# Step accounting of the vector engine's MLP loop in a hand-synchronised two-layer ViT tower

A Trainium2 kernel in raw Bass, reviewed for correctness before it was run.

## The reference

~~~python
import numpy as np
import jax
import jax.numpy as jnp
def _softmax(x, axis=-1):
    return jax.nn.softmax(x, axis=axis)
def _gelu(x):
    return jax.nn.gelu(x, approximate=True)
def _silu(x):
    return jax.nn.silu(x)
def _sigmoid(x):
    return jax.nn.sigmoid(x)
def _layernorm(x, axis=-1, eps=1e-05):
    m = jnp.mean(x, axis=axis, keepdims=True)
    v = jnp.var(x, axis=axis, keepdims=True)
    return (x - m) / jnp.sqrt(v + eps)
def _scatter_add(tgt, idx, src, axis=0):
    return tgt.at[idx].add(src)
def _segment_sum(src, seg, n):
    return jax.ops.segment_sum(src, seg, n)
kernel_name = 'mk_vit_tower_d2_tok_img1024_r4_13e01c'
def setup_inputs(seed: int=0):
    np.random.seed(seed)
    _w = jnp.asarray
    def _rec_inputs():
        import jax
        import jax.numpy as jnp
        _rk = jax.random.key(seed)
        x = -0.000222058 + 0.999998 * jax.random.normal(jax.random.fold_in(_rk, 1), (64, 3, 64, 64), jnp.float32)
        return x
    x = _rec_inputs()
    def _L0_tok_setup():
        import jax, jax.numpy as jnp
        import numpy as np
        IMG, PS, C, OUT = (64, 16, 3, 256)
        NP = IMG // PS
        IN_FEAT = C * PS * PS
        key = jax.random.key(seed)
        k1, k2, k3, k4 = jax.random.split(key, 4)
        x = jax.random.normal(k1, (128, C, IMG, IMG), dtype=jnp.float32)
        W = jax.random.normal(k2, (OUT, IN_FEAT), dtype=jnp.float32) / np.sqrt(IN_FEAT)
        b = jax.random.normal(k3, (OUT,), dtype=jnp.float32) * 0.01
        pos_emb = jax.random.normal(k4, (NP * NP, OUT), dtype=jnp.float32)
        return {'x': x, 'W': W, 'b': b, 'pos_emb': pos_emb}
    _L0_tok_all = _L0_tok_setup()
    _L0_tok_in = {k: v for k, v in _L0_tok_all.items() if k in ('W', 'b', 'pos_emb')}
    del _L0_tok_all
    def _L0_attn_setup():
        import jax, jax.numpy as jnp
        import numpy as np
        import math
        N_HEADS, D_HEAD, D_MODEL = (16, 64, 256)
        B, S = (4, 512)
        NEG_MASK = -100000.0
        key = jax.random.key(seed)
        ks = jax.random.split(key, 9)
        bound = math.sqrt(6.0 / (D_MODEL + D_HEAD))
        def w(k):
            return jax.random.uniform(k, (N_HEADS, D_MODEL, D_HEAD), jnp.float32, -bound, bound)
        return {'x': jax.random.normal(ks[0], (B, S, D_MODEL), jnp.float32), 'Q_w': w(ks[1]), 'Q_b': jnp.zeros((N_HEADS, D_HEAD), jnp.float32), 'K_w': w(ks[2]), 'K_b': jnp.zeros((N_HEADS, D_HEAD), jnp.float32), 'V_w': w(ks[3]), 'V_b': jnp.zeros((N_HEADS, D_HEAD), jnp.float32), 'O_w': jax.random.uniform(ks[4], (N_HEADS, D_HEAD, D_MODEL), jnp.float32, -bound, bound), 'O_b': jnp.zeros((D_MODEL,), jnp.float32)}
    _L0_attn_all = _L0_attn_setup()
    _L0_attn_in = {k: v for k, v in _L0_attn_all.items() if k in ('Q_w', 'Q_b', 'K_w', 'K_b', 'V_w', 'V_b', 'O_w', 'O_b')}
    del _L0_attn_all
    def _L0_ffn_setup():
        import jax, jax.numpy as jnp
        import numpy as np
        EXP_W, MAN_W = (4, 3)
        EXP_MAC, MAN_MAC = (5, 10)
        B, S, D = (8, 512, 256)
        H = 4 * D
        def float_quantize(x, exp, man):
            bias = 2 ** (exp - 1) - 1
            min_exp = 1 - bias
            max_val = (2.0 - 2.0 ** (-man)) * 2.0 ** bias
            ax = jnp.abs(x)
            e = jnp.floor(jnp.log2(jnp.where(ax > 0, ax, 1.0)))
            e = jnp.maximum(e, float(min_exp))
            scale = jnp.exp2(e - man)
            q = jnp.round(x / scale) * scale
            q = jnp.where(jnp.abs(q) > max_val, jnp.sign(x) * jnp.inf, q)
            return jnp.where(ax == 0, x, q)
        key = jax.random.key(seed)
        k = jax.random.split(key, 5)
        return {'x': jax.random.normal(k[0], (B, S, D), dtype=jnp.float32), 'w1': jax.random.normal(k[1], (H, D), dtype=jnp.float32) * 0.02, 'b1': jax.random.normal(k[2], (H,), dtype=jnp.float32) * 0.02, 'w2': jax.random.normal(k[3], (D, H), dtype=jnp.float32) * 0.02, 'b2': jax.random.normal(k[4], (D,), dtype=jnp.float32) * 0.02}
    _L0_ffn_all = _L0_ffn_setup()
    _L0_ffn_in = {k: v for k, v in _L0_ffn_all.items() if k in ('w1', 'b1', 'w2', 'b2')}
    del _L0_ffn_all
    def _L1_attn_setup():
        import jax, jax.numpy as jnp
        import numpy as np
        B, L, E, H, D = (4, 512, 256, 16, 64)
        def alibi_matrix(n, n_heads, causal=True):
            idx = jnp.arange(n, dtype=jnp.float32)
            dists = -jnp.abs(idx[None, :] - idx[:, None])
            slopes = 2.0 ** (-jnp.linspace(1.0, 8.0, n_heads, dtype=jnp.float32))
            alibi = slopes[:, None, None] * dists[None, :, :]
            if causal:
                causal_ok = idx[:, None] >= idx[None, :]
                alibi = jnp.where(causal_ok[None, :, :], alibi, -jnp.inf)
            return alibi[None]
        key = jax.random.key(seed)
        k1, k2, k3 = jax.random.split(key, 3)
        X = jax.random.normal(k1, (B, L, E), dtype=jnp.float32)
        s_in = 1.0 / np.sqrt(E)
        s_hd = 1.0 / np.sqrt(H * D)
        W_qkv = jax.random.uniform(k2, (E, H * 3 * D), jnp.float32, -s_in, s_in)
        b_qkv = jnp.zeros((H * 3 * D,), jnp.float32)
        W_out = jax.random.uniform(k3, (H * D, E), jnp.float32, -s_hd, s_hd)
        b_out = jnp.zeros((E,), jnp.float32)
        return {'X': X, 'W_qkv': W_qkv, 'b_qkv': b_qkv, 'W_out': W_out, 'b_out': b_out}
    _L1_attn_all = _L1_attn_setup()
    _L1_attn_in = {k: v for k, v in _L1_attn_all.items() if k in ('W_qkv', 'b_qkv', 'W_out', 'b_out')}
    del _L1_attn_all
    def _L1_ffn_setup():
        import jax, jax.numpy as jnp
        import numpy as np
        INT8_MAX = 127.0
        def _absmax_scale(x, axes):
            amax = jnp.max(jnp.abs(x), axis=axes, keepdims=True)
            return jnp.maximum(amax, 1e-12) / INT8_MAX
        key = jax.random.key(seed)
        k1, k2 = jax.random.split(key)
        lhs = jax.random.normal(k1, (4, 2048, 256), dtype=jnp.float32)
        rhs = jax.random.normal(k2, (256, 256), dtype=jnp.float32)
        return {'lhs': lhs, 'rhs': rhs}
    _L1_ffn_all = _L1_ffn_setup()
    _L1_ffn_in = {k: v for k, v in _L1_ffn_all.items() if k in ('rhs',)}
    del _L1_ffn_all
    return {'x': x, 'L0_tok_W': _L0_tok_in['W'], 'L0_tok_b': _L0_tok_in['b'], 'L0_tok_pos_emb': _L0_tok_in['pos_emb'], 'L0_attn_Q_w': _L0_attn_in['Q_w'], 'L0_attn_Q_b': _L0_attn_in['Q_b'], 'L0_attn_K_w': _L0_attn_in['K_w'], 'L0_attn_K_b': _L0_attn_in['K_b'], 'L0_attn_V_w': _L0_attn_in['V_w'], 'L0_attn_V_b': _L0_attn_in['V_b'], 'L0_attn_O_w': _L0_attn_in['O_w'], 'L0_attn_O_b': _L0_attn_in['O_b'], 'L0_ffn_w1': _L0_ffn_in['w1'], 'L0_ffn_b1': _L0_ffn_in['b1'], 'L0_ffn_w2': _L0_ffn_in['w2'], 'L0_ffn_b2': _L0_ffn_in['b2'], 'L1_attn_W_qkv': _L1_attn_in['W_qkv'], 'L1_attn_b_qkv': _L1_attn_in['b_qkv'], 'L1_attn_W_out': _L1_attn_in['W_out'], 'L1_attn_b_out': _L1_attn_in['b_out'], 'L1_ffn_rhs': _L1_ffn_in['rhs']}
def reference(x, L0_tok_W, L0_tok_b, L0_tok_pos_emb, L0_attn_Q_w, L0_attn_Q_b, L0_attn_K_w, L0_attn_K_b, L0_attn_V_w, L0_attn_V_b, L0_attn_O_w, L0_attn_O_b, L0_ffn_w1, L0_ffn_b1, L0_ffn_w2, L0_ffn_b2, L1_attn_W_qkv, L1_attn_b_qkv, L1_attn_W_out, L1_attn_b_out, L1_ffn_rhs):
    import jax
    import jax.numpy as jnp
    def _L0_tok_ref(x, W, b, pos_emb):
        import jax, jax.numpy as jnp
        import numpy as np
        IMG, PS, C, OUT = (64, 16, 3, 256)
        NP = IMG // PS
        IN_FEAT = C * PS * PS
        B = x.shape[0]
        p = x.reshape(B, C, NP, PS, NP, PS).transpose(0, 1, 2, 4, 3, 5)
        p = p.transpose(0, 2, 3, 1, 4, 5)
        p = p.reshape(B, NP * NP, IN_FEAT)
        out = jnp.einsum('bnf,of->bno', p, W) + b + pos_emb
        return out
    def _L0_attn_ref(x, Q_w, Q_b, K_w, K_b, V_w, V_b, O_w, O_b):
        import jax, jax.numpy as jnp
        import numpy as np
        import math
        N_HEADS, D_HEAD, D_MODEL = (16, 64, 256)
        B, S = (4, 512)
        NEG_MASK = -100000.0
        q = jnp.einsum('bpm,hmd->bphd', x, Q_w) + Q_b
        k = jnp.einsum('bpm,hmd->bphd', x, K_w) + K_b
        v = jnp.einsum('bpm,hmd->bphd', x, V_w) + V_b
        logits = jnp.einsum('bqhd,bkhd->bhqk', q, k) / math.sqrt(D_HEAD)
        s = logits.shape[-1]
        causal = jnp.triu(jnp.ones((s, s), dtype=bool), k=1)
        logits = jnp.where(causal, NEG_MASK, logits)
        scores = jax.nn.softmax(logits, axis=-1)
        attn = jnp.einsum('bhqk,bkhd->bqhd', scores, v)
        return jnp.einsum('bqhd,hdm->bqm', attn, O_w) + O_b
    def _L0_ffn_ref(x, w1, b1, w2, b2):
        import jax, jax.numpy as jnp
        import numpy as np
        EXP_W, MAN_W = (4, 3)
        EXP_MAC, MAN_MAC = (5, 10)
        B, S, D = (8, 512, 256)
        H = 4 * D
        def float_quantize(x, exp, man):
            bias = 2 ** (exp - 1) - 1
            min_exp = 1 - bias
            max_val = (2.0 - 2.0 ** (-man)) * 2.0 ** bias
            ax = jnp.abs(x)
            e = jnp.floor(jnp.log2(jnp.where(ax > 0, ax, 1.0)))
            e = jnp.maximum(e, float(min_exp))
            scale = jnp.exp2(e - man)
            q = jnp.round(x / scale) * scale
            q = jnp.where(jnp.abs(q) > max_val, jnp.sign(x) * jnp.inf, q)
            return jnp.where(ax == 0, x, q)
        h = jax.nn.relu(jnp.einsum('bsd,hd->bsh', x, w1) + b1)
        hq = float_quantize(h, EXP_W, MAN_W)
        wq = float_quantize(w2, EXP_W, MAN_W)
        bq = float_quantize(b2, EXP_MAC, MAN_MAC)
        out = jnp.einsum('bsh,dh->bsd', hq, wq) + bq
        out = float_quantize(out, EXP_MAC, MAN_MAC)
        return out
    def _L1_attn_ref(X, W_qkv, b_qkv, W_out, b_out):
        import jax, jax.numpy as jnp
        import numpy as np
        B, L, E, H, D = (4, 512, 256, 16, 64)
        def alibi_matrix(n, n_heads, causal=True):
            idx = jnp.arange(n, dtype=jnp.float32)
            dists = -jnp.abs(idx[None, :] - idx[:, None])
            slopes = 2.0 ** (-jnp.linspace(1.0, 8.0, n_heads, dtype=jnp.float32))
            alibi = slopes[:, None, None] * dists[None, :, :]
            if causal:
                causal_ok = idx[:, None] >= idx[None, :]
                alibi = jnp.where(causal_ok[None, :, :], alibi, -jnp.inf)
            return alibi[None]
        b, l, _ = X.shape
        qkv = X @ W_qkv + b_qkv
        qkv = qkv.reshape(b, l, H, 3, D)
        Q, K, V = (qkv[..., 0, :], qkv[..., 1, :], qkv[..., 2, :])
        scale = D ** 0.5
        alibi = alibi_matrix(l, H, causal=True)
        scores = jnp.einsum('bqhd,bkhd->bhqk', Q, K) / scale + alibi
        weights = jax.nn.softmax(scores, axis=-1)
        attn = jnp.einsum('bhqk,bkhd->bqhd', weights, V)
        attn = attn.reshape(b, l, H * D)
        return attn @ W_out + b_out
    def _L1_ffn_ref(lhs, rhs):
        import jax, jax.numpy as jnp
        import numpy as np
        INT8_MAX = 127.0
        def _absmax_scale(x, axes):
            amax = jnp.max(jnp.abs(x), axis=axes, keepdims=True)
            return jnp.maximum(amax, 1e-12) / INT8_MAX
        lhs_scale = _absmax_scale(lhs, (2,))
        rhs_scale = _absmax_scale(rhs, (0,))
        q_lhs = jnp.clip(jnp.round(lhs / lhs_scale), -INT8_MAX, INT8_MAX).astype(jnp.int8)
        q_rhs = jnp.clip(jnp.round(rhs / rhs_scale), -INT8_MAX, INT8_MAX).astype(jnp.int8)
        acc = jax.lax.dot_general(q_lhs, q_rhs, (((2,), (0,)), ((), ())), preferred_element_type=jnp.int32)
        return acc.astype(jnp.float32) * lhs_scale * rhs_scale
    h = _L0_tok_ref(x, L0_tok_W, L0_tok_b, L0_tok_pos_emb)
    h = h + _L0_attn_ref(_layernorm(h, axis=-1), L0_attn_Q_w, L0_attn_Q_b, L0_attn_K_w, L0_attn_K_b, L0_attn_V_w, L0_attn_V_b, L0_attn_O_w, L0_attn_O_b)
    h = h + _L0_ffn_ref(_layernorm(h, axis=-1), L0_ffn_w1, L0_ffn_b1, L0_ffn_w2, L0_ffn_b2)
    h = h + _L1_attn_ref(_layernorm(h, axis=-1), L1_attn_W_qkv, L1_attn_b_qkv, L1_attn_W_out, L1_attn_b_out)
    h = h + _L1_ffn_ref(_layernorm(h, axis=-1), L1_ffn_rhs)
    return h
_drawn_inputs = setup_inputs
def setup_inputs(seed=0):
    import zlib
    import numpy as np
    out = dict(_drawn_inputs(seed))
    spreads = {'L0_attn_Q_b': (0.0, 0.1),
     'L0_attn_K_b': (0.0, 0.8),
     'L0_attn_V_b': (0.0, 0.1),
     'L0_attn_O_b': (0.0, 0.1),
     'L1_attn_b_qkv': (0.0, 0.317),
     'L1_attn_b_out': (0.0, 0.1)}
    factors = {'L0_tok_b': 4.118, 'L0_ffn_b1': 7.534, 'L0_ffn_b2': 5.248}
    for name, (base, spread) in spreads.items():
        noise = np.random.default_rng([zlib.crc32(name.encode()), seed]).standard_normal(out[name].shape)
        drawn = base * np.exp(spread * noise) if base else spread * noise
        out[name] = jnp.asarray(drawn.astype(out[name].dtype))
    for name, factor in factors.items():
        out[name] = (out[name] * factor).astype(out[name].dtype)
    return out
~~~

## The kernel before

This version deadlocked:

~~~text
DeadlockException: Deadlock detected!
simulate(): machine quiescent with 38 timeline(s) still parked — deadlock:
  core 0 I-1557: parked on SemWait { wait: SyncWait { sync_type: semaphore, id: 100, ant_name: Some("act_full"), wait_mode: sem_ge_reg, wait_value: None, wait_reg: Some("Activation_tmp_1554") }, receive_overhead_ns: 8 }
  core 0 I-1559: parked on DeviceAcquire { device: Engine { engine: Activation, component: WAIT_STAGE }, role: OTHER, parts: DeviceParts { mask: 65535, mode: 0 } }
  core 0 I-2820: parked on SemWait { wait: SyncWait { sync_type: semaphore, id: 110, ant_name: Some("var_ready"), wait_mode: sem_ge_reg, wait_value: None, wait_reg: Some("Pool_tmp_163") }, receive_overhead_ns: 8 }
  core 0 I-2872: parked on SemWait { wait: SyncWait { sync_type: semaphore, id: 104, ant_name: Some("dve_step"), wait_mode: sem_ge_reg, wait_value: None, wait_reg: Some("DVE_tmp_2254") }, receive_overhead_ns: 11 }
  core 0 I-74: parked on SemWait { wait: SyncWait { sync_type: semaphore, id: 113, ant_name: Some("y_ready"), wait_mode: sem_ge_imm, wait_value: Some(2), wait_reg: None }, receive_overhead_ns: 0 }
  core 0 I-885: parked on DeviceAcquire { device: Engine { engine: PE, component: WAIT_STAGE }, role: OTHER, parts: DeviceParts { mask: 65535, mode: 0 } }
  core 0 I-885: parked on SemWait { wait: SyncWait { sync_type: semaphore, id: 103, ant_name: Some("dve_emptied"), wait_mode: sem_ge_reg, wait_value: None, wait_reg: Some("PE_tmp_882") }, receive_overhead_ns: 29 }
[cut]
~~~

~~~python
from contextlib import ExitStack
import numpy as np
import concourse.bass as bass
from concourse import mybir
ALU = mybir.AluOpType
ACT = mybir.ActivationFunctionType
AX = mybir.AxisListType
F32 = mybir.dt.float32
BF16 = mybir.dt.bfloat16
FP16 = mybir.dt.float16
FP8 = mybir.dt.float8e4
P = 128
IMAGES, PATCHES, D, HEADS, DH = 64, 16, 256, 16, 64
TOKENS = IMAGES * PATCHES
TILES = TOKENS // P
HALVES = 2
HT = TILES // HALVES
HALF = HT * P
KD = D // P
FEAT = 3 * 16 * 16
KF = FEAT // P
PAIRS = HEADS // 2
QUADS = HEADS // 4
HDIM = HEADS * DH
FFN = 4 * D
KH = FFN // P
WIN = 32
GROUPS = P // WIN
UNIT = 4 * HT
EPS = 1e-5
NEG_MASK = -100000.0
FAR = -3.0e38
INT8_MAX = 127.0
MAGIC = 1.5 * 2.0 ** 23
A_SETUP = 4
A_FIRST = HT
QK_AT = [0, 8, 14, 20]
V_AT = [4, 24]
T_AT = 28
AV_AT = [12, 18, 32, 34]
A_ATTN = 36
A_FFN = KH + HT
A_BASE = [A_SETUP + A_FIRST]
for uses in (A_ATTN, A_FFN, A_ATTN):
    A_BASE.append(A_BASE[-1] + HALVES * uses)
D_ATTN = PAIRS + HT // 2
D_OUT = HT // 2
D_BASE = [HALVES * D_OUT]
for uses in (D_ATTN, D_OUT, D_ATTN):
    D_BASE.append(D_BASE[-1] + HALVES * uses)
A_RING, D_RING = 4, 2
def build(nc, t):
    with ExitStack() as ctx:
        def sb(name, shape, dt=F32):
            return ctx.enter_context(nc.sbuf_tensor(name, shape, dt))
        def sem(name):
            return ctx.enter_context(nc.semaphore(name))
        patches = sb("patches", [P, KF, TOKENS])
        tok_w = sb("tok_w", [P, KF, D])
        tok_bias = sb("tok_bias", [P, D])
        pos = sb("pos", [P, D])
        wqkv = [sb(f"wqkv{l}", [P, KD, 3 * HDIM]) for l in range(2)]
        wo = [sb(f"wo{l}", [P, PAIRS, D]) for l in range(2)]
        bqkv = [sb(f"bqkv{l}", [P, 3 * PAIRS]) for l in range(2)]
        bq8 = [sb(f"bq8_{l}", [P, PAIRS]) for l in range(2)]
        bo = [sb(f"bo{l}", [P, D]) for l in range(2)]
        w1 = sb("w1", [P, KD, FFN])
        b1 = sb("b1", [P, KH])
        w2 = sb("w2", [P, KH, D])
        w2q = sb("w2q", [P, KH, D], FP8)
        b2 = sb("b2", [P, D])
        b2q = sb("b2q", [P, D], FP16)
        keep = sb("keep", [P, WIN])
        masked = sb("masked", [P, WIN])
        alibi = sb("alibi", [P, HEADS, WIN])
        ident = sb("ident", [P, P])
        identb = sb("identb", [P, P], BF16)
        ones = sb("ones", [P, P])
        h = sb("h", [P, TILES, D])
        xn = sb("xn", [P, HT, D])
        xt = sb("xt", [P, KD, HALF])
        qt = sb("qt", [P, 2, 2, HALF])
        kt = sb("kt", [P, 2, 2, HALF])
        v = sb("v", [P, 2, HT, HDIM // 2])
        ot = patches[:, 0:PAIRS * HALF // TOKENS, :].rearrange("p k (a n) -> p (k a) n", n=HALF)
        S = sb("S", [P, 2, UNIT, WIN])
        pt = sb("pt", [P, 2, UNIT, P])
        rowmax = sb("rowmax", [P, UNIT])
        rowsum = sb("rowsum", [P, UNIT])
        rinv = sb("rinv", [P, UNIT])
        hq = sb("hq", [P, KH, HALF], FP8)
        o16 = sb("o16", [P, 2, D], FP16)
        stats = sb("stats", [P, HT, 6])
        mv = sb("mv", [P, TILES, 2])
        veps = sb("veps", [P, HT])
        mhalf = sb("mhalf", [P, HT])
        rstd = sb("rstd", [P, TILES])
        rT = sb("rT", [P, KD, D])
        rmax = sb("rmax", [P, KD])
        rscale = sb("rscale", [P, KD])
        rrec = sb("rrec", [P, KD])
        rqT = sb("rqT", [P, KD, D], BF16)
        rdiag = sb("rdiag", [P, KD, P])
        rq = sb("rq", [P, KD, D], BF16)
        rsb = sb("rsb", [P, D])
        amax = sb("amax", [P, HT])
        tscale = sb("tscale", [P, HT])
        trec = sb("trec", [P, HT])
        xq = sb("xq", [P, HT, D], BF16)
        xqT = sb("xqT", [P, KD, HALF], BF16)
        scaled = sb("scaled", [P, 2, D])
        y = patches[:, KF - 1, :].rearrange("p (i d) -> p i d", d=D)
        abank = [ctx.enter_context(nc.psum_tensor(f"abank{i}", [P, 512], F32)) for i in range(A_RING)]
        dslot = [ctx.enter_context(nc.psum_tensor(f"dslot{i}", [P, 2, 512], F32)) for i in range(D_RING)]
        act_full = sem("act_full")
        act_emptied = sem("act_emptied")
        dve_full = sem("dve_full")
        dve_emptied = sem("dve_emptied")
        dve_step = sem("dve_step")
        shifted = sem("shifted")
        exped = sem("exped")
        pt_ready = sem("pt_ready")
        xn_ready = sem("xn_ready")
        xq_ready = sem("xq_ready")
        var_ready = sem("var_ready")
        rstd_ready = sem("rstd_ready")
        h_biased = sem("h_biased")
        y_ready = sem("y_ready")
        y_out = sem("y_out")
        pool_step = sem("pool_step")
        consts = sem("consts")
        setup = sem("setup")
        rq_ready = sem("rq_ready")
        tokb_ready = sem("tokb_ready")
        loaded = {}
        loads = [
            ("rT", rT[:, :, :], t["rT"]), ("tok_w", tok_w[:, :, :], t["tok_w"]),
            ("patches0", patches[:, :, 0:HALF], t["patches"][:, :, 0:HALF]),
            ("tok_bias", tok_bias[:, :], t["tok_bias"]), ("pos", pos[:, :], t["pos"]),
            ("patches1", patches[:, :, HALF:TOKENS], t["patches"][:, :, HALF:TOKENS]),
            ("bqkv0", bqkv[0][:, :], t["bqkv0"]), ("wqkv0", wqkv[0][:, :, :], t["wqkv0"]),
            ("keep", keep[:, :], t["keep"]), ("masked", masked[:, :], t["masked"]),
            ("bo0", bo[0][:, :], t["bo0"]), ("wo0", wo[0][:, :, :], t["wo0"]),
            ("w2", w2[:, :, :], t["w2"]), ("b2", b2[:, :], t["b2"]),
            ("w1", w1[:, :, :], t["w1"]), ("b1", b1[:, :], t["b1"]),
            ("bqkv1", bqkv[1][:, :], t["bqkv1"]), ("wqkv1", wqkv[1][:, :, :], t["wqkv1"]),
            ("alibi", alibi[:, :, :], t["alibi"]),
            ("bo1", bo[1][:, :], t["bo1"]), ("wo1", wo[1][:, :, :], t["wo1"]),
        ]
        for name, _, _ in loads:
            loaded[name] = sem("ld_" + name)
        block = ctx.enter_context(nc.Block())
        @block.sync
        def _(sp):
            for name, dst, src in loads:
                sp.dma_start(dst, src).then_inc(loaded[name], 16)
            out = t["out"].rearrange("(t p) d -> p t d", p=P)
            for i in range(TILES // 2):
                sp.wait_ge(y_ready, 2 * i + 2)
                at = (2 * i) % HT
                sp.dma_start(out[:, 2 * i:2 * i + 2, :], y[:, at:at + 2, :]).then_inc(y_out, 16)
            sp.wait_ge(y_out, 16 * (TILES // 2))
        @block.gpsimd
        def _(pool):
            pool.memset(ident[:, :], 0.0).then_inc(pool_step, 1)
            pool.wait_ge(pool_step, 1)
            pool.affine_select(out=ident[:, :], in_=ident[:, :], compare_op=ALU.not_equal, fill=1.0, base=0,
                               pattern=[[-1, P]], channel_multiplier=1).then_inc(pool_step, 1)
            pool.wait_ge(pool_step, 2)
            pool.tensor_copy(identb[:, :], ident[:, :]).then_inc(consts, 1)
            pool.memset(ones[:, :], 1.0).then_inc(consts, 1)
            pool.memset(mhalf[:, :], -0.5).then_inc(consts, 1)
            pool.memset(pt[:, 0, :, :], 0.0).then_inc(consts, 1)
            pool.memset(pt[:, 1, :, :], 0.0).then_inc(consts, 1)
            pool.wait_ge(loaded["tok_bias"], 16)
            pool.wait_ge(loaded["pos"], 16)
            pool.tensor_tensor(tok_bias[:, :], tok_bias[:, :], pos[:, :], ALU.add).then_inc(tokb_ready, 1)
            pool.wait_ge(consts, 3)
            def power(k, half):
                pool.wait_ge(var_ready, k + 1)
                pool.tensor_tensor(rstd[:, bass.ds(half * HT, HT)], veps[:, :], mhalf[:, :], ALU.pow)\
                    .then_inc(rstd_ready, 1)
            def attention(layer, stage):
                pool.wait_ge(loaded[f"bo{layer}"], 16)
                with pool.Fori(0, HALVES) as half:
                    pool.wait_ge(xn_ready, half + (2 * stage + 1))
                    for i in range(HT):
                        at = h[:, bass.ds(half * HT + i, 1), :]
                        last = pool.tensor_tensor(at, at, bo[layer][:, :].rearrange("p (a d) -> p a d", a=1),
                                                  ALU.add)
                    last.then_inc(h_biased, 1)
                    power(half + (2 * stage + 2), half)
            for half in range(HALVES):
                power(half, half)
            attention(0, 0)
            with pool.Fori(0, HALVES) as half:
                power(half + 4, half)
            attention(1, 2)
        @block.tensor
        def _(pe):
            def a_use(n, at):
                if not (isinstance(n, int) and n < A_RING):
                    pe.wait_ge(act_emptied, n + (1 - A_RING))
                return abank[at % A_RING]
            def d_use(n, at):
                if not (isinstance(n, int) and n < D_RING):
                    pe.wait_ge(dve_emptied, n + (1 - D_RING))
                return dslot[at % D_RING]
            def transposes(n, at):
                for i in range(HT):
                    bank = a_use(n + i, at + i)
                    for k in range(KD):
                        mm = pe.transpose(bank[:, k * P:(k + 1) * P], xn[:, i, k * P:(k + 1) * P], ident[:, :])
                    mm.then_inc(act_full, 1)
            pe.wait_ge(consts, 2)
            pe.wait_ge(rq_ready, 2)
            for k in range(KD):
                bank = a_use(k, k)[:, 0:D // 2].bitcast(BF16)
                for c in range(KD):
                    mm = pe.transpose(bank[:, c * P:(c + 1) * P], rqT[:, c, k * P:(k + 1) * P], identb[:, :])
                mm.then_inc(act_full, 1)
            for c in range(KD):
                pe.matmul(a_use(KD + c, KD + c)[:, 0:P], ones[:, :], rdiag[:, c, :], start=True, stop=True)\
                    .then_inc(act_full, 1)
            pe.wait_ge(loaded["tok_w"], 16)
            for half in range(HALVES):
                pe.wait_ge(loaded[f"patches{half}"], 16)
                for s in range(D_OUT):
                    slot = d_use(half * D_OUT + s, s)
                    for e in range(2):
                        i = half * HT + 2 * s + e
                        for k in range(KF):
                            mm = pe.matmul(slot[:, e, 0:D], patches[:, k, i * P:(i + 1) * P], tok_w[:, k, :],
                                           start=(k == 0), stop=(k == KF - 1))
                    mm.then_inc(dve_full, 1)
            pe.wait_ge(xn_ready, 1)
            transposes(A_SETUP, A_SETUP)
            def attention(layer, stage):
                pe.wait_ge(loaded[f"wqkv{layer}"], 16)
                pe.wait_ge(loaded[f"wo{layer}"], 16)
                w, wout = wqkv[layer], wo[layer]
                with pe.Fori(0, HALVES) as half:
                    a0 = half * A_ATTN + A_BASE[stage]
                    d0 = half * D_ATTN + D_BASE[stage]
                    def project_qk(q):
                        at = QK_AT[q]
                        for j in range(2):
                            for which in range(2):
                                bank = a_use(a0 + at, at)
                                col = which * HDIM + (2 * q + j) * P
                                for k in range(KD):
                                    mm = pe.matmul(bank[:, :], w[:, k, col:col + P], xt[:, k, :],
                                                   start=(k == 0), stop=(k == KD - 1))
                                mm.then_inc(act_full, 1)
                                at += 1
                    def project_v(c):
                        for i in range(HT):
                            at = V_AT[c] + i
                            bank = a_use(a0 + at, at)
                            col = 2 * HDIM + c * (HDIM // 2)
                            for k in range(KD):
                                mm = pe.matmul(bank[:, :], xt[:, k, i * P:(i + 1) * P],
                                               w[:, k, col:col + HDIM // 2], start=(k == 0), stop=(k == KD - 1))
                            mm.then_inc(act_full, 1)
                    def scores(q):
                        pe.wait_ge(act_emptied, a0 + (QK_AT[q] + 4))
                        for j in range(2):
                            slot = d_use(d0 + (2 * q + j), j)
                            for e in range(2):
                                lo = e * DH
                                for i in range(HT):
                                    cols = slice(i * P, (i + 1) * P)
                                    mm = pe.matmul(slot[:, e, cols], qt[lo:lo + DH, q % 2, j, cols],
                                                   kt[lo:lo + DH, q % 2, j, cols], start=True, stop=True)
                            mm.then_inc(dve_full, 1)
                    def attend(q):
                        pe.wait_ge(act_emptied, a0 + (V_AT[q // 2] + HT))
                        pe.wait_ge(pt_ready, half * QUADS + ((stage // 2) * HALVES * QUADS + q + 1))
                        for j in range(2):
                            at = AV_AT[q] + j
                            bank = a_use(a0 + at, at)
                            for e in range(2):
                                head = (4 * q + 2 * j + e) % (HEADS // 2)
                                for i in range(HT):
                                    mm = pe.matmul(bank[e * DH:(e + 1) * DH, i * P:(i + 1) * P],
                                                   v[:, q // 2, i, head * DH:(head + 1) * DH],
                                                   pt[:, q % 2, (2 * j + e) * HT + i, :], start=True, stop=True)
                            mm.then_inc(act_full, 1)
                    pe.wait_ge(act_emptied, a0)
                    project_qk(0)
                    project_v(0)
                    scores(0)
                    for q in range(1, QUADS):
                        project_qk(q)
                        scores(q)
                        if q < QUADS - 1:
                            attend(q - 1)
                    project_v(1)
                    pe.wait_ge(xn_ready, half + (2 * stage + 2))
                    transposes(a0 + T_AT, T_AT)
                    attend(2)
                    attend(3)
                    pe.wait_ge(act_emptied, a0 + A_ATTN)
                    for s in range(D_OUT):
                        slot = d_use(d0 + (PAIRS + s), s)
                        for e in range(2):
                            i = 2 * s + e
                            for k in range(PAIRS):
                                mm = pe.matmul(slot[:, e, 0:D], ot[:, k, i * P:(i + 1) * P], wout[:, k, :],
                                               start=(k == 0), stop=(k == PAIRS - 1))
                        mm.then_inc(dve_full, 1)
            def mlp(stage):
                pe.wait_ge(loaded["w1"], 16)
                pe.wait_ge(setup, 1)
                with pe.Fori(0, HALVES) as half:
                    a0 = half * A_FFN + A_BASE[stage]
                    d0 = half * D_OUT + D_BASE[stage]
                    pe.wait_ge(act_emptied, a0)
                    for f in range(KH):
                        bank = a_use(a0 + f, f)
                        for k in range(KD):
                            mm = pe.matmul(bank[:, :], w1[:, k, f * P:(f + 1) * P], xt[:, k, :],
                                           start=(k == 0), stop=(k == KD - 1))
                        mm.then_inc(act_full, 1)
                    pe.wait_ge(xn_ready, half + (2 * stage + 2))
                    transposes(a0 + KH, KH)
                    pe.wait_ge(act_emptied, a0 + KH)
                    for s in range(D_OUT):
                        slot = d_use(d0 + s, s)
                        for e in range(2):
                            i = 2 * s + e
                            for f in range(KH):
                                mm = pe.matmul(slot[:, e, 0:D], hq[:, f, i * P:(i + 1) * P], w2q[:, f, :],
                                               start=(f == 0), stop=(f == KH - 1))
                        mm.then_inc(dve_full, 1)
            attention(0, 0)
            mlp(1)
            attention(1, 2)
            for half in range(HALVES):
                a0 = A_BASE[3] + half * HT
                pe.wait_ge(xq_ready, half + 1)
                for i in range(HT):
                    bank = a_use(a0 + i, i)[:, 0:D // 2].bitcast(BF16)
                    for k in range(KD):
                        mm = pe.transpose(bank[:, k * P:(k + 1) * P], xq[:, i, k * P:(k + 1) * P], identb[:, :])
                    mm.then_inc(act_full, 1)
                for s in range(D_OUT):
                    slot = d_use(D_BASE[3] + half * D_OUT + s, s)
                    pe.wait_ge(act_emptied, a0 + 2 * s + 2)
                    for e in range(2):
                        i = 2 * s + e
                        for k in range(KD):
                            mm = pe.matmul(slot[:, e, 0:D], xqT[:, k, i * P:(i + 1) * P], rq[:, k, :],
                                           start=(k == 0), stop=(k == KD - 1))
                    mm.then_inc(dve_full, 1)
        @block.scalar
        def _(act):
            def empty(n, at, dst, func=ACT.Copy, cols=None, **kw):
                act.wait_ge(act_full, n + 1)
                src = abank[at % A_RING][:, :] if cols is None else cols(abank[at % A_RING])
                act.activation(dst, src, func, **kw).then_inc(act_emptied, 1)
            def empty_transposes(n, at):
                for i in range(HT):
                    empty(n + i, at + i, xt[:, :, i * P:(i + 1) * P],
                          cols=lambda bank: bank[:, 0:D].rearrange("p (k n) -> p k n", k=KD))
            for k in range(KD):
                empty(k, k, rq[:, k, :], cols=lambda bank: bank[:, 0:D // 2].bitcast(BF16))
            for c in range(KD):
                empty(KD + c, KD + c, rsb[:, c * P:(c + 1) * P], cols=lambda bank: bank[:, 0:P])
            empty_transposes(A_SETUP, A_SETUP)
            def attention(layer, stage):
                act.wait_ge(loaded[f"bqkv{layer}"], 16)
                act.wait_ge(setup, 2 + layer)
                with act.Fori(0, HALVES) as half:
                    a0 = half * A_ATTN + A_BASE[stage]
                    def empty_qk(q, j):
                        pair, at = 2 * q + j, QK_AT[q] + 2 * j
                        empty(a0 + at, at, qt[:, q % 2, j, :], ACT.Identity,
                              bias=bq8[layer][:, pair:pair + 1], scale=DH ** -0.5)
                        empty(a0 + (at + 1), at + 1, kt[:, q % 2, j, :], ACT.Identity,
                              bias=bqkv[layer][:, PAIRS + pair:PAIRS + pair + 1])
                    def empty_v(c):
                        for i in range(HT):
                            at = V_AT[c] + i
                            empty(a0 + at, at, v[:, c, i, :])
                    def exp(q):
                        act.wait_ge(shifted, half * QUADS + ((stage // 2) * HALVES * QUADS + q + 1))
                        act.activation(S[:, q % 2, :, :], S[:, q % 2, :, :], ACT.Exp).then_inc(exped, 1)
                    def empty_o(q):
                        for j in range(2):
                            pair, at = 2 * q + j, AV_AT[q] + j
                            empty(a0 + at, at, ot[:, pair, :], ACT.Identity,
                                  bias=bqkv[layer][:, 2 * PAIRS + pair:2 * PAIRS + pair + 1])
                    empty_qk(0, 0)
                    empty_qk(0, 1)
                    empty_v(0)
                    for q in range(1, QUADS):
                        empty_qk(q, 0)
                        exp(q - 1)
                        empty_qk(q, 1)
                        if q < QUADS - 1:
                            empty_o(q - 1)
                    empty_v(1)
                    exp(3)
                    empty_transposes(a0 + T_AT, T_AT)
                    empty_o(2)
                    empty_o(3)
            attention(0, 0)
            act.wait_ge(loaded["b1"], 16)
            with act.Fori(0, HALVES) as half:
                a0 = half * A_FFN + A_BASE[1]
                for f in range(KH):
                    empty(a0 + f, f, hq[:, f, :], ACT.Relu, bias=b1[:, f:f + 1], saturate=False)
                empty_transposes(a0 + KH, KH)
            attention(1, 2)
            for half in range(HALVES):
                a0 = A_BASE[3] + half * HT
                for i in range(HT):
                    empty(a0 + i, i, xqT[:, :, i * P:(i + 1) * P],
                          cols=lambda bank: bank[:, 0:D // 2].bitcast(BF16).rearrange("p (k n) -> p k n", k=KD))
        @block.vector
        def _(dve):
            done = [0, 0]
            def step(ins):
                done[1] += 1
                ins.then_inc(dve_step, 1)
            def settle(off=0):
                dve.wait_ge(dve_step, off + (done[0] + done[1]))
            dve.wait_ge(loaded["rT"], 16)
            step(dve.tensor_reduce(rmax[:, :], rT[:, :, :], AX.X, ALU.max, apply_absolute_value=True))
            settle()
            step(dve.tensor_scalar(rscale[:, :], rmax[:, :], 1e-12, 1.0 / INT8_MAX, ALU.max, ALU.mult))
            settle()
            step(dve.reciprocal(rrec[:, :], rscale[:, :]))
            settle()
            for c in range(KD):
                step(dve.tensor_scalar(rT[:, c, :], rT[:, c, :], rrec[:, c:c + 1], MAGIC, ALU.mult, ALU.add))
            settle()
            step(dve.tensor_scalar(rT[:, :, :], rT[:, :, :], MAGIC + INT8_MAX, MAGIC - INT8_MAX,
                                   ALU.min, ALU.max))
            settle()
            dve.tensor_scalar(rqT[:, :, :], rT[:, :, :], MAGIC, None, ALU.subtract).then_inc(rq_ready, 1)
            dve.wait_ge(consts, 1)
            for c in range(KD):
                last = dve.tensor_scalar(rdiag[:, c, :], ident[:, :], rscale[:, c:c + 1], None, ALU.mult)
            last.then_inc(rq_ready, 1)
            def statistics(half):
                settle(off_of[0])
                for i in range(HT):
                    step(dve.bn_stats(stats[:, i, :], h[:, bass.ds(half * HT + i, 1), :]))
                settle(off_of[0])
                for i in range(HT):
                    step(dve.bn_aggr(mv[:, bass.ds(half * HT + i, 1), :], stats[:, i, :]))
                settle(off_of[0])
                dve.tensor_scalar(veps[:, :], mv[:, bass.ds(half * HT, HT), 1:2], EPS, None, ALU.add)\
                    .then_inc(var_ready, 1)
            def normalise(k, half):
                dve.wait_ge(rstd_ready, k + 1)
                for i in range(HT):
                    last = dve.tensor_scalar(xn[:, i, :], h[:, bass.ds(half * HT + i, 1), :],
                                             mv[:, bass.ds(half * HT + i, 1), 0:1],
                                             rstd[:, bass.ds(half * HT + i, 1)], ALU.subtract, ALU.mult)
                last.then_inc(xn_ready, 1)
            off_of = [0]
            dve.wait_ge(tokb_ready, 1)
            for half in range(HALVES):
                for s in range(D_OUT):
                    dve.wait_ge(dve_full, half * D_OUT + s + 1)
                    for e in range(2):
                        ins = dve.tensor_tensor(h[:, half * HT + 2 * s + e, :], dslot[s][:, e, 0:D],
                                                tok_bias[:, :], ALU.add)
                        if e == 0:
                            step(ins)
                    ins.then_inc(dve_emptied, 1)
                dve.wait_ge(dve_emptied, (half + 1) * D_OUT)
                statistics(half)
                if half == 0:
                    normalise(0, 0)
            dve.wait_ge(loaded["w2"], 16)
            dve.tensor_copy(w2q[:, :, :], w2[:, :, :], saturate=False).then_inc(setup, 1)
            for layer in range(2):
                dve.wait_ge(loaded[f"bqkv{layer}"], 16)
                dve.tensor_scalar(bq8[layer][:, :], bqkv[layer][:, 0:PAIRS], DH ** -0.5, None, ALU.mult)\
                    .then_inc(setup, 1)
            dve.wait_ge(loaded["b2"], 16)
            dve.tensor_copy(b2q[:, :], b2[:, :]).then_inc(setup, 1)
            def attention(layer, stage, steps):
                done[0] += done[1]
                done[1] = 0
                if layer == 0:
                    dve.wait_ge(loaded["keep"], 16)
                    dve.wait_ge(loaded["masked"], 16)
                    dve.wait_ge(consts, 5)
                else:
                    dve.wait_ge(loaded["alibi"], 16)
                with dve.Fori(0, HALVES) as half:
                    a0 = half * A_ATTN + A_BASE[stage]
                    d0 = half * D_ATTN + D_BASE[stage]
                    off = half * steps
                    off_of[0] = off
                    def softmax_shift(q):
                        s = S[:, q % 2, :, :]
                        for j in range(2):
                            dve.wait_ge(dve_full, d0 + (2 * q + j + 1))
                            for g in range(GROUPS):
                                rows = slice(g * WIN, (g + 1) * WIN)
                                src = dslot[j][rows, :, :].rearrange("p e (i k) -> p e i k", k=P)[:, :, :, rows]
                                dst = S[rows, q % 2, j * 2 * HT:(j + 1) * 2 * HT, :]\
                                    .rearrange("p (e i) k -> p e i k", e=2)
                                if layer == 0:
                                    m = keep[rows, :].rearrange("p (e i k) -> p e i k", e=1, i=1)\
                                        .broadcast_to([WIN, 2, HT, WIN])
                                else:
                                    head = 4 * q + 2 * j
                                    m = alibi[rows, head:head + 2, :].rearrange("p e (i k) -> p e i k", i=1)\
                                        .broadcast_to([WIN, 2, HT, WIN])
                                ins = dve.tensor_tensor(dst, src, m, ALU.mult if layer == 0 else ALU.add)
                                if g < GROUPS - 1:
                                    step(ins)
                            ins.then_inc(dve_emptied, 1)
                        dve.wait_ge(dve_emptied, d0 + (2 * q + 2))
                        if layer == 0:
                            settle(off)
                            m = masked[:, :].rearrange("p (u k) -> p u k", u=1).broadcast_to([P, UNIT, WIN])
                            step(dve.tensor_tensor(s, s, m, ALU.add))
                        settle(off)
                        step(dve.tensor_reduce(rowmax[:, :], s, AX.X, ALU.max))
                        settle(off)
                        m = rowmax[:, :].rearrange("p (u k) -> p u k", k=1).broadcast_to([P, UNIT, WIN])
                        dve.tensor_tensor(s, s, m, ALU.subtract).then_inc(shifted, 1)
                    def softmax_finish(q):
                        unit = half * QUADS + ((stage // 2) * HALVES * QUADS + q + 1)
                        s = S[:, q % 2, :, :]
                        dve.wait_ge(exped, unit)
                        step(dve.tensor_reduce(rowsum[:, :], s, AX.X, ALU.add))
                        settle(off)
                        step(dve.reciprocal(rinv[:, :], rowsum[:, :]))
                        settle(off)
                        m = rinv[:, :].rearrange("p (u k) -> p u k", k=1).broadcast_to([P, UNIT, WIN])
                        step(dve.tensor_tensor(s, s, m, ALU.mult))
                        settle(off)
                        reader = AV_AT[q - 2] if q >= 2 else AV_AT[q + 2] - A_ATTN
                        dve.wait_ge(act_full, a0 + (reader + 2))
                        for g in range(GROUPS):
                            rows = slice(g * WIN, (g + 1) * WIN)
                            last = dve.transpose(pt[rows, q % 2, :, rows], S[rows, q % 2, :, :])
                        last.then_inc(pt_ready, 1)
                    for q in range(QUADS):
                        softmax_shift(q)
                        softmax_finish(q)
                        if q == 1:
                            normalise(half + (2 * stage + 1), 1 - half)
                    dve.wait_ge(h_biased, half + (layer * HALVES + 1))
                    for s in range(D_OUT):
                        dve.wait_ge(dve_full, d0 + (PAIRS + s + 1))
                        for e in range(2):
                            at = h[:, bass.ds(half * HT + 2 * s + e, 1), :]
                            ins = dve.tensor_tensor(at, dslot[s][:, e:e + 1, 0:D], at, ALU.add)
                            if e == 0:
                                step(ins)
                        ins.then_inc(dve_emptied, 1)
                    dve.wait_ge(dve_emptied, d0 + D_ATTN)
                    statistics(half)
                assert done[1] == steps, done
                done[1] *= HALVES
            attention(0, 0, QUADS * 11 + 2 + 2 * HT)
            MLP_STEPS = 2 * HT + 2 * HT + 2
            done[0] += done[1]
            done[1] = 0
            dve.wait_ge(setup, 4)
            with dve.Fori(0, HALVES) as half:
                off_of[0] = half * MLP_STEPS
                d0 = half * D_OUT + D_BASE[1]
                normalise(half + 3, 1 - half)
                for s in range(D_OUT):
                    dve.wait_ge(dve_full, d0 + (s + 1))
                    for e in range(2):
                        ins = dve.tensor_tensor(o16[:, e, :], dslot[s][:, e, 0:D], b2q[:, :], ALU.add)
                        step(ins) if e == 0 else ins.then_inc(dve_emptied, 1)
                    dve.wait_ge(dve_emptied, d0 + (s + 1))
                    settle(off_of[0])
                    for e in range(2):
                        at = h[:, bass.ds(half * HT + 2 * s + e, 1), :]
                        step(dve.tensor_tensor(at, at, o16[:, e:e + 1, :], ALU.add))
                    settle(off_of[0])
                statistics(half)
            assert done[1] == 3 * 2 + 2 * HT, done
            done[1] *= HALVES
            attention(1, 2, QUADS * 10 + 2 + 2 * HT)
            off_of[0] = 0
            for half in range(HALVES):
                if half == 1:
                    dve.wait_ge(act_full, A_BASE[3] + HT)
                    normalise(7, 1)
                dve.wait_ge(xn_ready, 7 + half)
                step(dve.tensor_reduce(amax[:, :], xn[:, :, :], AX.X, ALU.max, apply_absolute_value=True))
                settle()
                step(dve.tensor_scalar(tscale[:, :], amax[:, :], 1e-12, 1.0 / INT8_MAX, ALU.max, ALU.mult))
                settle()
                step(dve.reciprocal(trec[:, :], tscale[:, :]))
                settle()
                for i in range(HT):
                    step(dve.tensor_scalar(xn[:, i, :], xn[:, i, :], trec[:, i:i + 1], MAGIC,
                                           ALU.mult, ALU.add))
                settle()
                step(dve.tensor_scalar(xn[:, :, :], xn[:, :, :], MAGIC + INT8_MAX, MAGIC - INT8_MAX,
                                       ALU.min, ALU.max))
                settle()
                dve.tensor_scalar(xq[:, :, :], xn[:, :, :], MAGIC, None, ALU.subtract).then_inc(xq_ready, 1)
                if half == 0:
                    dve.wait_ge(act_emptied, A_SETUP)
                for s in range(D_OUT):
                    n = D_BASE[3] + half * D_OUT + s
                    dve.wait_ge(dve_full, n + 1)
                    for e in range(2):
                        ins = dve.scalar_tensor_tensor(out=scaled[:, e, :], in0=dslot[s][:, e, 0:D],
                                                       scalar=tscale[:, 2 * s + e:2 * s + e + 1],
                                                       in1=rsb[:, :], op0=ALU.mult, op1=ALU.mult)
                        step(ins) if e == 0 else ins.then_inc(dve_emptied, 1)
                    dve.wait_ge(dve_emptied, n + 1)
                    settle()
                    if half == 1:
                        dve.wait_ge(y_out, 16 * (s + 1))
                    for e in range(2):
                        i = 2 * s + e
                        ins = dve.tensor_tensor(y[:, i, :], scaled[:, e, :], h[:, half * HT + i, :], ALU.add)
                        ins.then_inc(y_ready, 1)
                    if s == 0 or half == 0:
                        dve.wait_ge(y_ready, half * HT + 2 * s + 2)
def kernel(**inputs):
    import concourse.bacc as bacc
    from concourse.bass_utils import run_bass_kernel_spmd
    x = {k: np.asarray(a) for k, a in inputs.items()}
    def chunks(w):
        return w.reshape(-1, P, w.shape[1]).transpose(1, 0, 2)
    def rows(b):
        return np.broadcast_to(b.reshape(1, -1), (P, b.size))
    def columns(b):
        return b.reshape(-1, P).T
    img = x["x"].reshape(IMAGES, 3, 4, 16, 4, 16)
    arrays = {
        "patches": chunks(img.transpose(1, 3, 5, 0, 2, 4).reshape(FEAT, TOKENS)),
        "tok_w": chunks(x["L0_tok_W"].T),
        "tok_bias": rows(x["L0_tok_b"]),
        "pos": np.tile(x["L0_tok_pos_emb"], (P // PATCHES, 1)),
    }
    l0 = [x[f"L0_attn_{n}_w"].transpose(1, 0, 2).reshape(D, HDIM) for n in "QKV"]
    arrays["wqkv0"] = chunks(np.concatenate(l0, axis=1))
    arrays["bqkv0"] = columns(np.concatenate([x[f"L0_attn_{n}_b"].reshape(-1) for n in "QKV"]))
    arrays["wo0"] = chunks(x["L0_attn_O_w"].reshape(HDIM, D))
    arrays["bo0"] = rows(x["L0_attn_O_b"])
    l1 = x["L1_attn_W_qkv"].reshape(D, HEADS, 3, DH).transpose(0, 2, 1, 3).reshape(D, 3 * HDIM)
    arrays["wqkv1"] = chunks(l1)
    arrays["bqkv1"] = columns(x["L1_attn_b_qkv"].reshape(HEADS, 3, DH).transpose(1, 0, 2).reshape(-1))
    arrays["wo1"] = chunks(x["L1_attn_W_out"])
    arrays["bo1"] = rows(x["L1_attn_b_out"])
    arrays["w1"] = chunks(x["L0_ffn_w1"].T)
    arrays["b1"] = columns(x["L0_ffn_b1"])
    arrays["w2"] = chunks(x["L0_ffn_w2"].T)
    arrays["b2"] = rows(x["L0_ffn_b2"])
    arrays["rT"] = chunks(x["L1_ffn_rhs"].T)
    f32 = np.float32
    q, k = np.arange(P)[:, None] % WIN, np.arange(WIN)[None, :]
    same, causal = q // PATCHES == k // PATCHES, q >= k
    arrays["keep"] = (same & causal).astype(f32)
    arrays["masked"] = np.where(same, np.where(causal, f32(0), f32(NEG_MASK)), f32(FAR))
    slopes = f32(2) ** (-np.linspace(1.0, 8.0, HEADS, dtype=f32))
    distance = -np.abs(q - k).astype(f32)
    arrays["alibi"] = np.where((same & causal)[:, None, :], slopes[None, :, None] * distance[:, None, :], f32(FAR))
    arrays = {n: np.ascontiguousarray(a) for n, a in arrays.items()}
    nc = bacc.Bacc("TRN2", target_bir_lowering=False, num_devices=1)
    t = {n: nc.dram_tensor(n + "_dram", a.shape, mybir.dt.from_np(a.dtype), kind="ExternalInput").ap()
         for n, a in arrays.items()}
    t["out"] = nc.dram_tensor("out_dram", (TOKENS, D), F32, kind="ExternalOutput").ap()
    build(nc, t)
    r = run_bass_kernel_spmd(nc, [{n + "_dram": a for n, a in arrays.items()}], core_ids=[0])
    return r.results[0]["out_dram"].reshape(IMAGES, PATCHES, D)
~~~

## The change

The kernel runs patch embedding, two attention layers, an FP8-quantised MLP and an int8 matmul. Hand-written semaphores order five engine streams, and hardware loops run over two 512-token halves. Inside each loop the vector engine orders its own dependent instructions by waiting on `dve_step`, with a per-trip offset equal to the steps one trip performs. The change derives the MLP offset from the loop body, three steps per output slot plus two per statistics tile. It also makes the assertion check that same constant, so the second trip waits for counts that are actually reached.

~~~diff
--- before.py
+++ after.py
@@ -563,9 +563,9 @@
                     statistics(half)
                 assert done[1] == steps, done
                 done[1] *= HALVES
             attention(0, 0, QUADS * 11 + 2 + 2 * HT)
-            MLP_STEPS = 2 * HT + 2 * HT + 2
+            MLP_STEPS = 3 * D_OUT + 2 * HT
             done[0] += done[1]
             done[1] = 0
             dve.wait_ge(setup, 4)
             with dve.Fori(0, HALVES) as half:
@@ -583,9 +583,9 @@
                         at = h[:, bass.ds(half * HT + 2 * s + e, 1), :]
                         step(dve.tensor_tensor(at, at, o16[:, e:e + 1, :], ALU.add))
                     settle(off_of[0])
                 statistics(half)
-            assert done[1] == 3 * 2 + 2 * HT, done
+            assert done[1] == MLP_STEPS, done
             done[1] *= HALVES
             attention(1, 2, QUADS * 10 + 2 + 2 * HT)
             off_of[0] = 0
             for half in range(HALVES):
~~~

## The check

The check is the build for the chip, then a run in the instruction-level simulator with its race detector on. The run must end, and the outputs must be finite and agree with the reference within bounds. The ways it can end:

A. it passes
B. a data race: two accesses to the same memory (SBUF, PSUM or DRAM) that nothing orders, a PSUM bank conflict among them
C. a semaphore race: a wait that different increments can meet, or an increment or clear that is not ordered with a wait and can change what the wait sees
D. deadlock or hang: instructions wait on each other for ever, whether the build finds the cycle, the simulator stops, or the run times out
E. NaN or inf turns up in an output or on the way
F. wrong values: finite, but they differ from the reference by more than the check allows
G. a read of memory that was never written or still holds another tile's data, or an access out of bounds
H. the build refuses the kernel: no space, an operand or instruction that the hardware rules do not allow, or a check of the builder such as low-precision accumulation
I. the chip stops the program with an error

## The review, before the run

**The changed count.** HT = 4 and D_OUT = 2. An MLP trip makes one step for the `e == 0` write of `o16` and two for the `h` adds, per slot, so 6. `statistics` adds 4 `bn_stats` and 4 `bn_aggr`, so 14 in all. `3 * D_OUT + 2 * HT` is 14. The old 18 made trip 1 wait four counts too high, which fits the parked DVE wait on `dve_step`. After the loop, `done[1] *= HALVES` gives 28, so attention 1 starts from the right base.

**Attention step counts.** Layer 0 makes 6 group steps, 1 mask, 1 max and 3 finish steps per quad, which is 11. Layer 1 drops the mask and makes 10. Both add 2 + 8, matching the `steps` arguments.

**Ring counts.** `A_BASE` is 8, 80, 104, 176, all multiples of 4. `D_BASE` is 4, 24, 28, 48, all even. Ring positions therefore agree with use numbers. PE and ACT visit uses 0..35 of an attention trip in the same order. The final `d_use(48)` waits for 47, and 48 is reached.

**Normalisation chain.** `var_ready` and `rstd_ready` reach 8 through powers 0..7. `xn_ready` also reaches 8, and the final waits are 7 and 8. `veps` is rewritten only after a `normalise` has waited for the Pool read. `h_biased` reaches 3 and 4 for layer 1. No cycle found.

**Buffers used again.**
- `xn`: PE's transposes precede the `dve_full` that DVE awaits before rewriting.
- `S` and `pt`: `pt_ready`, then `attend`, then later scores order the transposes before reuse.
- `hq`, `xt`, `ot`, `xqT`: ACT writes only after an `act_full` that PE issues behind the old readers.
- `xq`: half 1 waits for `act_full` of 180.
- `scaled`: the self-wait on `y_ready` closes its reuse.
- PSUM: four single banks plus two double banks fill eight; engines meet on a bank only through full/emptied counts.

**Numerics and layout.** Patch order, head order, the folded V bias, ALiBi distance modulo 32 and block-diagonal masking match the reference. `FAR` stays finite after the row-max subtraction. FP8 e4 with `saturate=False` matches the 4/3 quantiser. Reciprocal instead of division may flip a rare int8 rounding, a small error. `pt` is zeroed before use. The build already accepted all of this code.

**Least trusted place: `y_out`.** The old run stopped before this tail, so nothing has exercised it. All four output DMAs increment the one semaphore: `sp.dma_start(out[:, 2 * i:2 * i + 2, :], y[:, at:at + 2, :]).then_inc(y_out, 16)`. SP waits only for `y_ready` between them, so DMA 1 can start at `y_ready` 4 while DMA 0 is still in flight.

In half 1, slot 0, DVE executes `dve.wait_ge(y_out, 16 * (s + 1))`, a wait for 16, before overwriting `y[:, 0:2]`, which DMA 0 reads. With both in flight, 16 can be made from either DMA's increments or a mixture. The Trainium skill's page "DMA: Bandwidth & Descriptors" says one queue does not complete DMAs in order, and that two in-flight DMAs sharing a semaphore can satisfy the earlier threshold too soon.

Slot 1 repeats the problem. It waits for 32 while DMA 2 may already have started at `y_ready` 6. Only the closing wait for 64 covers every increment. The loads avoid this by giving each transfer its own `loaded[name]`.

In simulated time DMAs 0 and 1 are probably long finished at that wait, so values should come out right. No program order proves it. A detector that treats same-queue DMAs as ordered would let the kernel pass, which is the main uncertainty.

Chances: A 36%, B 6%, C 47%, D 3%, E 1%, F 5%, G 1%, H 0.5%, I 0.5%.

Forecast: C

## The result

The version failed with a semaphore race.

~~~text
SemaphoreRace: DVE (I-2786) waits for semaphore $114 y_out >= 16, which can be met by SP (I-74) (incremented it to 16) and also by SP (I-76) (incremented it to 32): on hardware the wait may pass after either.
~~~

## The repair

A later version passed the same check. Against the failing version:

~~~diff
--- before.py
+++ after.py
@@ -109,7 +109,7 @@
         xq = sb("xq", [P, HT, D], BF16)
         xqT = sb("xqT", [P, KD, HALF], BF16)
         scaled = sb("scaled", [P, 2, D])
-        y = patches[:, KF - 1, :].rearrange("p (i d) -> p i d", d=D)
+        y = patches[:, KF - 2:KF, :].rearrange("p k (i d) -> p (k i) d", d=D)
         abank = [ctx.enter_context(nc.psum_tensor(f"abank{i}", [P, 512], F32)) for i in range(A_RING)]
         dslot = [ctx.enter_context(nc.psum_tensor(f"dslot{i}", [P, 2, 512], F32)) for i in range(D_RING)]
         act_full = sem("act_full")
@@ -157,8 +157,7 @@
             out = t["out"].rearrange("(t p) d -> p t d", p=P)
             for i in range(TILES // 2):
                 sp.wait_ge(y_ready, 2 * i + 2)
-                at = (2 * i) % HT
-                sp.dma_start(out[:, 2 * i:2 * i + 2, :], y[:, at:at + 2, :]).then_inc(y_out, 16)
+                sp.dma_start(out[:, 2 * i:2 * i + 2, :], y[:, 2 * i:2 * i + 2, :]).then_inc(y_out, 16)
             sp.wait_ge(y_out, 16 * (TILES // 2))
         @block.gpsimd
         def _(pool):
@@ -619,11 +618,9 @@
                         step(ins) if e == 0 else ins.then_inc(dve_emptied, 1)
                     dve.wait_ge(dve_emptied, n + 1)
                     settle()
-                    if half == 1:
-                        dve.wait_ge(y_out, 16 * (s + 1))
                     for e in range(2):
-                        i = 2 * s + e
-                        ins = dve.tensor_tensor(y[:, i, :], scaled[:, e, :], h[:, half * HT + i, :], ALU.add)
+                        i = half * HT + 2 * s + e
+                        ins = dve.tensor_tensor(y[:, i, :], scaled[:, e, :], h[:, i, :], ALU.add)
                         ins.then_inc(y_ready, 1)
                     if s == 0 or half == 0:
                         dve.wait_ge(y_ready, half * HT + 2 * s + 2)
~~~

## Which parts matter

Each of these was run through the same check:

- only the part of the repair at lines 112 to 112 (from `y = patches[:, KF - 1, :].rearrange("p (i d) -> p i d", d=D)`) of the failing version: failed with a semaphore race, as before
- only the part of the repair at lines 160 to 161 (from `at = (2 * i) % HT`) of the failing version: was refused by the build ("IndexError: slice (Some(4), Some(6), None) for dimension 1 is out of range [0, 4] for [128, 4, 256] /   line 674, in kernel: build(nc, t) /   line 153, in build: @block.sync")
- only the part of the repair at lines 622 to 626 (from `if half == 1:`) of the failing version: was refused by the build ("IndexError: index 4 for dimension 1 is out of range [0, 4) for [128, 4, 256]. Note bass does not support negative indexing. /   line 673, in kernel: build(nc, t) /   line 421, in build: @block.vector")
- the repair without its part at lines 112 to 112 (from `y = patches[:, KF - 1, :].rearrange("p (i d) -> p i d", d=D)`) of the failing version: was refused by the build ("IndexError: slice (Some(4), Some(6), None) for dimension 1 is out of range [0, 4] for [128, 4, 256] /   line 672, in kernel: build(nc, t) /   line 153, in build: @block.sync")
- the repair without its part at lines 160 to 161 (from `at = (2 * i) % HT`) of the failing version: gave wrong values ("output 0 (64, 16, 256): relative error 8.046e-01 (under 2e-2 is asked for); farthest at (34, 6, 204): 46.483909606933594 for -39.413516998291016")
- the repair without its part at lines 622 to 626 (from `if half == 1:`) of the failing version: failed with a semaphore race, as before

## Why

**The fault.** It lies in the output tail, which the changed lines do not touch. `y = patches[:, KF - 1, :].rearrange("p (i d) -> p i d", d=D)` gives four tiles of 256 columns, while the kernel writes eight output tiles. Half 1 must therefore reuse the four slots of half 0 while the DMAs that read them may still run.

Two pieces of code share `y_out` for this:

- SP issues four DMAs. Each ends in `.then_inc(y_out, 16)` and is held only by `sp.wait_ge(y_ready, 2 * i + 2)`, so the thresholds are 2, 4, 6 and 8.
- DVE, in half 1, executes `dve.wait_ge(y_out, 16 * (s + 1))` before it writes `y[:, i, :]`. Slot 0 waits for 16, slot 1 for 32.

**How the message arises.** In half 0 the vector engine adds 2 to `y_ready` per slot, reaching 4. It also waits for that 4 itself, because of `if s == 0 or half == 0:`. So before half 1 begins, the thresholds of DMA 0 (2) and DMA 1 (4) are both met.

SP waits on nothing between the two DMAs except `y_ready`. DMA 1 can be issued while DMA 0 is in flight, and nothing orders their increments.

The only DVE wait for 16 is in half 1, slot 0. DMA 2 needs `y_ready` 6, which only comes after that wait. By this count, I-74 and I-76 in the message are DMA 0 and DMA 1. Either may raise `y_out` to 16, while the wait means "DMA 0 has read `y[:, 0:2, :]`".

The wait for 32 in slot 1 has the same shape. DMA 2 becomes eligible after slot 0's two `y_ready` increments. The printed message names only the wait for 16, so no run shows that second wait being reported.

The closing `sp.wait_ge(y_out, 16 * (TILES // 2))` asks for 64, which needs all four DMAs.

**The MLP change.** `3 * D_OUT + 2 * HT` is 14, which is what one MLP trip performs; the old 18 was four too many. The failing version reached the tail, so this change removed what had kept the earlier version from getting there. It has no part in this race.

**The repair.** It gives all eight tiles their own place, so no slot is reused and no wait is needed.

- Line 112 widens `y` to `patches[:, KF - 2:KF, :]`, which is two chunks and eight tiles. `ot` occupies chunks 0 to 3, so chunks 4 and 5 are free of it. Alone, this part failed with the same race, because the wait was still there.
- Lines 622 to 626 delete the wait and index `y` by the global tile. The repair without this part still failed with the semaphore race, so these lines remove the fault. Alone they are refused, because index 4 is out of a four-tile `y`.
- Lines 160 to 161 make SP read the same global tile. Without them the race was gone but the values were wrong by 8.046e-01. DVE wrote half 1 into tiles 4 to 7 while SP still sent tiles 0 to 3. The farthest element is in image 34, whose tokens begin at 544, in the second half.

All three parts are thus needed. Together they cure the fault rather than silence the check: each `y` tile is written once and read once, and `y_ready` orders the read after the write.

**Not settled.** Deleting the wait while keeping four tiles was not run. It would leave half 1's writes unordered with DMA 0's reads. One semaphore per output DMA, or an SP wait for `y_out` of 16 * i before DMA i, should also make each threshold unambiguous; neither was run.

## On a chip

It could do harm. The Trainium skill's page "DMA: Bandwidth & Descriptors" says a DMA's 16 increments come from engines that finish independently and that two in-flight DMAs sharing a semaphore can meet the earlier threshold too soon, so DVE could overwrite `y[:, 0:2, :]` while DMA 0 still reads it and corrupt output tiles 0 and 1. No chip run is shown, and all of half 1's quantisation, transposes and first matmuls lie between the point where DMA 1 may be issued and the wait, so the overlap may be rare.

## The review in hindsight

The review forecast the right letter and named the exact wait. The deciding step was to set SP's issue condition against DVE's threshold: "DMA 1 can start at `y_ready` 4 while DMA 0 is still in flight." From that it concluded that "16 can be made from either DMA's increments or a mixture"; the tool reported the first of these and does not mention a mixture. It also noticed that the earlier deadlock had kept this tail from being exercised.

It held back 36% for a pass because "A detector that treats same-queue DMAs as ordered would let the kernel pass". The page it cited denies such an order on hardware, and the tool's message speaks of what the wait may do on hardware. One line would have firmed up the overlap: in half 0 DVE itself waits for `y_ready` 4, so DMA 1's threshold is certainly met before half 1 starts.

## What to carry to other kernels

When several DMAs increment one semaphore, a wait for less than the total need not identify a particular DMA if a later one can be issued before the earlier ones have completed. For each such wait, list the transfers already eligible to run and see whether another could supply the count. After a deadlock is fixed, review the code that the stuck run never reached as if it were new. Where space allows, giving every transfer a buffer of its own that is not rewritten afterwards removes the need for the reuse wait, but producer and consumer indices must move together: widening `y` and moving only the producer gave wrong values here.
